# A change to a kernel

A Trainium2 kernel in raw Bass. Each change is traced through the code before it is run; then its result is given, and at the end why.

## The inputs

From the reference program:

~~~python
kernel_name = 'mk_adaln_d1_jaxref_r4_3fa73c'
~~~

The reference program's inputs, by name, type and shape:

~~~text
L0_attn_h_t: float32 [4, 1024, 256]
L0_attn_W_DQ: float32 [256, 32]
L0_attn_b_DQ: float32 [32]
L0_attn_W_UQ: float32 [32, 1024]
L0_attn_b_UQ: float32 [1024]
L0_attn_W_DKV: float32 [256, 32]
L0_attn_b_DKV: float32 [32]
L0_attn_W_UK: float32 [32, 1024]
L0_attn_b_UK: float32 [1024]
L0_attn_W_UV: float32 [32, 1024]
L0_attn_b_UV: float32 [1024]
L0_attn_W_QR: float32 [32, 256]
L0_attn_b_QR: float32 [256]
L0_attn_W_KR: float32 [256, 32]
L0_attn_b_KR: float32 [32]
L0_attn_W_O: float32 [1024, 256]
L0_attn_b_O: float32 [256]
L0_ffn_router_w: float32 [8, 256]
L0_ffn_w1: float32 [8, 256, 1024]
L0_ffn_b1: float32 [8, 1024]
L0_ffn_w2: float32 [8, 1024, 256]
L0_ffn_b2: float32 [8, 256]
L0_c: float32 [4, 256]
L0_wmod: float32 [256, 1536]
~~~

## The kernel

This version passes the check below. Parts that the changes do not touch are left out, as marked.

~~~python
from contextlib import ExitStack
import numpy as np
import concourse.bass as bass
from concourse import mybir
fp32 = mybir.dt.float32
fp16 = mybir.dt.float16
bf16 = mybir.dt.bfloat16
i32 = mybir.dt.int32
u32 = mybir.dt.uint32
ALU = mybir.AluOpType
ACT = mybir.ActivationFunctionType
AX = mybir.AxisListType
P = 128
B, S, D = 4, 1024, 256
H, DK, DC, DR = 8, 128, 32, 32
E, F = 8, 1024
N = B * S
CAP = -(-3 * N // (2 * E))
KD = D // P
ST = S // P
NT = N // P
SLOTS = E * CAP
ET = CAP // P
FT = F // P
# ... lines 25 to 31 left out
BLOCKS = E * ET
KRING = 4
def adaln_block(nc, h_t, W_DQ, b_DQ, W_UQ, b_UQ, W_DKV, b_DKV, W_UK, b_UK, W_UV, b_UV, W_QR, b_QR,
# ... lines 35 to 44 left out
    with ctx:
        def sem(name):
            return ctx.enter_context(nc.semaphore(name))
        def sb(scope, name, shape, dt=fp32):
            return scope.enter_context(nc.sbuf_tensor(name, shape, dt))
# ... lines 50 to 55 left out
        mod = sb(ctx, "mod", [P, B, 4, D])
        GA, SB_, CB, GB = range(4)
        proj = sb(ctx, "proj", [P, KD, D])
        attn_bias = sb(ctx, "attn_bias", [P, D])
# ... lines 60 to 68 left out
        token_parts = sb(ctx, "token_parts", [P, 2, NT], i32)
        x1 = sb(ctx, "x1", [P, NT, D])
# ... lines 71 to 77 left out
        inner = ExitStack()
        KA = sb(inner, "KA", [P, N], fp16)
        CQ = sb(inner, "CQ", [QROWS + 1, 2, N], fp16)
        KX = sb(inner, "KX", [QROWS + 1, KRING, S], fp16)
        VV = sb(inner, "VV", [P, NT, VP], fp16)
# ... lines 83 to 88 stand in the diff
        one = ExitStack()
        GROUP = 4
        NG = NT // GROUP
        xs = x1
        wk = sb(one, "wk", [P, KD, P])
        wq = sb(one, "wq", [P, KD, 3 * DC])
        bk = sb(one, "bk", [P, 1])
        bq = sb(one, "bq", [3 * DC, 1])
        uq = sb(one, "uq", [QROWS, H * DK])
        qr = sb(one, "qr", [QROWS, H, DR])
# ... lines 99 to 109 left out
        shiftT = sb(one, "shiftT", [P, 4, B])
        uqT = sb(one, "uqT", [P, H, P])
        ukvT = sb(one, "ukvT", [P, H, 2 * DC])
        G = sb(one, "G", [P, H, QROWS])
        stats = sb(one, "stats", [P, NT, 6])
        mv = sb(one, "mv", [P, NT, 2])
        vare = sb(one, "vare", [P, NT])
        rstd = sb(one, "rstd", [P, NT])
        nmr = sb(one, "nmr", [P, NT])
        xn = sb(one, "xn", [P, 4, GROUP, D])
# ... lines 120 to 126 stand in the diff
        v_ps = ps(one, "v_ps", [P, ST, P], fp16)
        x_in = [sem(f"x_in{g}") for g in range(NG)]
        rows_in = sem("rows_in")
        mod_w_in = sem("mod_w_in")
# ... lines 131 to 139 left out
        side_done = sem("side_done")
        prep = sem("prep")
        gate_steps = sem("gate_steps")
        gates_kept = sem("gates_kept")
        mod_in = sem("mod_in")
# ... lines 145 to 148 left out
        ln_xn = sem("ln_xn")
# ... lines 150 to 154 left out
        v_ready = sem("v_ready")
        v_done = sem("v_done")
        scaled = sem("scaled")
        gbias_done = sem("gbias_done")
# ... lines 159 to 164 stand in the diff
                def load(dst, src, sm):
                    sp.dma_start(dst, src).then_inc(sm, 16)
                def load_x(g):
                    load(xs[:, g * GROUP:(g + 1) * GROUP, :], x_tiles[:, g * GROUP:(g + 1) * GROUP, :], x_in[g])
# ... lines 169 to 188 left out
                sp.wait_ge(gate_steps, GATE_STEPS)
                sp.dma_start(kept_gates, gate_row[:].rearrange("b m d -> b (m d)")).then_inc(gates_kept, 16)
                sp.wait_ge(gates_kept, 16)
                sp.dma_start(mod[:].rearrange("p b m d -> p (b m d)"),
                             kept_gates.rearrange("(a b) n -> a (b n)", a=1).broadcast_to([P, B * 4 * D])).then_inc(mod_in, 16)
            @block.scalar
            def _(ac):
# ... lines 196 to 210 left out
                def normalise(g):
                    ac.wait_ge(ln_shift, g + 1)
                    if g >= 4:
                        ac.wait_ge(xT_ready, 2 * (g - 4) + 2)
                    for t in range(GROUP):
                        n = GROUP * g + t
                        nc.scalar.activation(xn[:, g % 4, t, :], xs[:, n, :], ACT.Identity, scale=rstd[:, n:n + 1],
                                             bias=nmr[:, n:n + 1]).then_inc(ln_xn, 1)
                def features(g):
# ... lines 220 to 225 left out
                    for k in range(KD):
                        ac.wait_ge(xT_ready, 2 * g + k + 1)
                        nc.scalar.activation(hT[:, b % 2, k, half * HALF:(half + 1) * HALF], t_ps[k][:],
                                             ACT.Identity, scale=shiftT[:, 2 + k, b:b + 1],
                                             bias=shiftT[:, k, b:b + 1]).then_inc(hT_ready, 1)
# ... lines 231 to 235 left out
                for b in range(B):
# ... lines 237 to 246 left out
                    nc.scalar.activation(CQ[0:3 * DC, 0, b * S:(b + 1) * S], q_ps[0:3 * DC, :], ACT.Identity,
                                         bias=bq[:]).then_inc(hi_done, 1)
# ... lines 249 to 296 left out
            def _(v):
# ... lines 298 to 312 left out
                def side_out(n):
# ... lines 314 to 317 left out
                    elif n == COLUMNS:
                        nc.vector.tensor_copy(shiftT[:, 0:2, :], bank[:, 0:2 * B].rearrange("p (m b) -> p m b", b=B)).then_inc(shift_done, 1)
                        nc.vector.tensor_scalar(shiftT[:, 2:4, :], bank[:, 2 * B:4 * B].rearrange("p (m b) -> p m b", b=B),
                                                1.0, None, ALU.add).then_inc(side_done, 1)
                    elif n < UQ:
                        m = 2 * (n - GATES)
                        nc.vector.tensor_copy(gate_row[:, m:m + 2, :], bank[0:B, :].rearrange("b (m d) -> b m d", m=2)).then_inc(side_done, 1)
                    elif n < UKV:
                        nc.vector.tensor_copy(uqT[:, 4 * (n - UQ):4 * (n - UQ) + 4, 0:QROWS],
                                              bank[:].rearrange("p (h c) -> p h c", h=4)[:, :, 0:QROWS]).then_inc(side_done, 1)
                    elif n == UKV:
                        nc.vector.tensor_copy(ukvT[:], bank[:].rearrange("p (h c) -> p h c", h=H)).then_inc(side_done, 1)
                    elif n < BIAS:
                        nc.vector.tensor_copy(proj[:, n - PROJ, :], bank[:, 0:D]).then_inc(side_done, 1)
                    elif n == BIAS:
                        nc.vector.tensor_copy(attn_bias[:], bank[:, 0:D]).then_inc(side_done, 1)
                    else:
                        i = n - FOLD
                        heads = slice(4 * i, 4 * i + 4)
                        nc.vector.tensor_scalar(G[:, heads, :], bank[:].rearrange("p (h c) -> p h c", h=4)[:, :, 0:QROWS],
                                                SCALE, None, ALU.mult).then_inc(side_done, 1)
                        v.wait_ge(side_done, n + 1)
# ... lines 340 to 342 left out
                def bound_gates():
                    v.wait_ge(side_done, UQ)
                    g = gate_row[:, 0:4:3, :]
                    nc.vector.tensor_scalar(sign[:], g, 0.0, 2.0, ALU.is_ge, ALU.mult).then_inc(gate_steps, 1)
                    nc.vector.scalar_tensor_tensor(size[:], g, -1.0, g, ALU.mult, ALU.max).then_inc(gate_steps, 1)
# ... lines 348 to 350 left out
                    nc.vector.scalar_tensor_tensor(g, sign[:], -1.0, g, ALU.add, ALU.mult).then_inc(gate_steps, 1)
                    nc.vector.tensor_scalar(gate_row[:, CB, :], gate_row[:, CB, :], 1.0, None, ALU.add).then_inc(gate_steps, 1)
                def keys_low(b):
                    at = slice(b * S, (b + 1) * S)
                    v.wait_ge(hi_done, 2 * b + 1)
                    nc.vector.scalar_tensor_tensor(KA[LR:P, at], k_ps[LR:P, :], bk[LR:P, :], KA[LR:P, at],
                                                   ALU.add, ALU.subtract).then_inc(lo_done, 1)
                def queries_low(b):
                    at = slice(b * S, (b + 1) * S)
                    v.wait_ge(hi_done, 2 * b + 2)
                    nc.vector.scalar_tensor_tensor(CQ[DC:2 * DC, 0, at], q_ps[DC:2 * DC, :], bq[DC:2 * DC, :],
                                                   CQ[DC:2 * DC, 0, at], ALU.add, ALU.subtract).then_inc(lo_done, 1)
                def take_values(b):
                    v.wait_ge(v_ready, b + 1)
                    tiles = slice(b * ST, (b + 1) * ST)
                    for low in range(2):
                        nc.vector.tensor_copy(VV[:, tiles, (1 - low) * DC:(2 - low) * DC],
                                              v_ps[:, :, low * LR:low * LR + DC]).then_inc(v_done, 1)
# ... lines 369 to 387 stand in the diff
                shift_of(0)
                spread(1)
                side_out(SHIFT)
# ... lines 391 to 404 left out
                nc.vector.tensor_copy(bvrep[:], cols[:, 88:96].unsqueeze(2).broadcast_to([P, H, P])).then_inc(cols_done, 1)
# ... lines 406 to 417 left out
                nc.vector.tensor_copy(block_of[:], iota_i[:, 2 * E + 1 + P:2 * E + 1 + P + BLOCKS])
# ... lines 419 to 422 left out
                side_out(PROJ + 1)
                shift_of(7)
                queries_low(1)
# ... lines 426 to 442 stand in the diff
                def turn(g):
                    te.wait_ge(ln_xn, GROUP * g + GROUP)
                    for k in range(KD):
# ... lines 446 to 449 left out
                        for t in range(GROUP):
# ... lines 451 to 473 left out
                def side(n):
                    bank = t_ps[2]
                    if n:
                        te.wait_ge(side_done, n)
# ... lines 478 to 599 left out
        with nc.Block() as block:
# ... lines 601 to 672 left out
            def _(ac):
# ... lines 674 to 679 left out
                def keys(n, f):
                    ac.wait_ge(k_ready, 2 * n + f + 1)
                    nc.scalar.activation(KX[0:QROWS, n % KRING, f * HALF:(f + 1) * HALF], side_ps[0:QROWS, :],
                                         ACT.Copy).then_inc(kh_done, 1)
                def out_of_psum(n):
# ... lines 685 to 688 left out
                    nc.scalar.activation(raw[:], acc_ps[:, :, DC:VC], ACT.Copy).then_inc(raw_done, 1)
# ... lines 690 to 699 left out
            def _(pool):
                def subtract(n, k):
                    pool.wait_ge(exp_done, (n * ST + k) * 2 + 2)
                    nc.gpsimd.tensor_tensor(prob_lo[:, k, :], prob[:, k, :], prob_top[:, k, :],
                                            ALU.subtract).then_inc(sub_pool, 1)
                def normalise(n):
                    b, h = n // H, n % H
                    pool.wait_ge(summed, n + 1)
# ... lines 708 to 713 stand in the diff
                        subtract(n, kk)
# ... lines 715 to 720 stand in the diff
                    v.wait_ge(smax_ready, (n * ST + j) * 2 + f + 1)
                    if j == 0 and f == 0 and n >= 2:
                        v.wait_ge(max_done, n - 1)
                    nc.vector.tensor_reduce(part_max[:, n % 2, j, f:f + 1], x_ps[((n * ST + j) * 2 + f) % 3][:],
# ... lines 725 to 730 left out
                def keys_low(n, f):
                    v.wait_ge(kh_done, 2 * n + f + 1)
                    at = KX[LR:QROWS - 1, n % KRING, f * HALF:(f + 1) * HALF]
                    nc.vector.tensor_tensor(at, side_ps[LR:QROWS - 1, :], at, ALU.subtract).then_inc(kl_done, 1)
                def add_halves(n):
# ... lines 736 to 739 left out
                    nc.vector.tensor_tensor(both[:], acc_ps[:, :, 0:DC], raw[:, :, 0:DC], ALU.add).then_inc(summed, 1)
# ... lines 741 to 754 left out
        w1f = sb(four, "w1f", [P, KD, F])
        w2f = sb(four, "w2f", [P, FT, D])
        w1h = sb(four, "w1h", [P, 2, KD, F], fp16)
        w1l = sb(four, "w1l", [P, 2, KD, F], fp16)
        w2h = sb(four, "w2h", [P, 2, FT, D], fp16)
        w2l = sb(four, "w2l", [P, 2, FT, D], fp16)
        w1_e = w1.rearrange("e (k p) f -> e p k f", p=P)
        w2_e = w2.rearrange("e (f p) d -> e p f d", p=P)
        w1_in = sem("w1_in")
        w2_in = sem("w2_in")
        w1_high = sem("w1_high")
        w2_high = sem("w2_high")
        w1_low = sem("w1_low")
        w2_low = sem("w2_low")
        tokens_out = sem("tokens_out")
        gates_out = [sem(f"gates_out{n}") for n in range(2)]
        rows_out = [sem(f"rows_out{b}") for b in range(B)]
        collected = sem("collected")
        xb_clear = sem("xb_clear")
        xb_in = [sem(f"xb_in{n}") for n in range(ET)]
# ... lines 775 to 778 left out
        def rows_of(e, s):
            nc.gpsimd.indirect_dma_start(
                out=xb[:, s, :], out_offset=None, in_=token_rows,
                in_offset=bass.IndirectOffsetOnAxis(ap=who(e, s), axis=0),
                bounds_check=N - 1, oob_is_err=False).then_inc(xb_in[s], 16)
        HS = 3 * ST
        three = ExitStack()
        stage = sb(three, "stage", [P, 2, KD, P])
        hs = sb(three, "hs", [P, HS, D])
        gb_row = sb(three, "gb_row", [P, 2, ST, D])
        hsT = sb(three, "hsT", [P, 2, KD, P])
        st3 = sb(three, "st3", [P, NT, 6])
# ... lines 791 to 796 stand in the diff
        ranked = sb(three, "ranked", [P, ST, E])
        best = sb(three, "best", [P, ST])
        onehot = sb(three, "onehot", [P, ST, E], fp16)
        seen = sb(three, "seen", [P, E])
        earlier = sb(three, "earlier", [P, E], fp16)
        picked = sb(three, "picked", [P, ST, E])
        pos = sb(three, "pos", [P, ST])
        start_of = sb(three, "start_of", [P, ST])
        kept = sb(three, "kept", [P, ST])
        slot_f = sb(three, "slot_f", [P, ST])
# ... lines 807 to 811 left out
        block_hot = sb(three, "block_hot", [P, ST, BLOCKS], fp16)
        token_hot = sb(three, "token_hot", [P, 2, ST, BLOCKS], fp16)
        lane_hot = sb(three, "lane_hot", [P, ST, P], fp16)
        oT_ps = [ps(three, f"oT_ps{n}", [P, KD, P]) for n in range(2)]
        a_ps = [ps(three, f"a_ps{n}", [P, HALF]) for n in range(2)]
        tr_ps = [ps(three, f"tr_ps{n}", [P, KD, P]) for n in range(2)]
        lp_ps = [ps(three, f"lp_ps{n}", [P, 3, ST, E]) for n in range(2)]
        table_f = sb(three, "table_f", [P, 2, BLOCKS])
        o_turned = sem("o_turned")
        staged = sem("staged")
        projected = sem("projected")
        x1_done = sem("x1_done")
        stat3 = sem("stat3")
# ... lines 825 to 832 stand in the diff
        logits = sem("logits")
        exps3 = sem("exps3")
        route = sem("route")
        pos_ready = sem("pos_ready")
        tabled = sem("tabled")
        weighted = sem("weighted")
        NROUTE = 22
# ... lines 840 to 846 stand in the diff
                    yield g, j, GROUP * g + j
        def routed_at(g):
            return g // 2 - 2 if g % 2 == 0 and g >= 4 else None
        def tabled_at(g):
            return g // 2 - 2 if g % 2 == 1 and g >= 5 else None
        with nc.Block() as block:
            @block.sync
            def _(sp):
                sp.dma_start(w1f[:], w1_e[0]).then_inc(w1_in, 16)
                sp.dma_start(w2f[:], w2_e[0]).then_inc(w2_in, 16)
                def gates(b):
                    sp.wait_ge(weighted, (b + 1) * ST)
                    sp.dma_start(tbuf_tiles[:, b * ST:(b + 1) * ST, D:2 * D], gb_row[:, b % 2, :, :]).then_inc(gates_out[b % 2], 16)
                for b in range(B):
                    tiles = slice(b * ST, (b + 1) * ST)
                    sp.wait_ge(x1_done, (b + 1) * ST)
                    sp.dma_start(out_tiles[:, tiles, :], x1[:, tiles, :]).then_inc(tokens_out, 16)
                    sp.dma_start(tbuf_tiles[:, tiles, 0:D], x1[:, tiles, :]).then_inc(tokens_out, 16)
                    if b >= 2:
                        gates(b - 2)
                    sp.wait_ge(modulated, (b + 1) * ST)
# ... lines 868 to 877 stand in the diff
                    ac.wait_ge(o_turned, n + 1)
# ... lines 879 to 888 stand in the diff
                        ac.wait_ge(logits, n - 1)
                    nc.scalar.activation(hsT[:, n % 2, :, :], tr_ps[n % 2][:], ACT.Copy).then_inc(turned_out, 1)
                def exponentials(b):
                    ac.wait_ge(route, b * NROUTE + R_BELOW)
                    if b:
                        ac.wait_ge(route, (b - 1) * NROUTE + R_TOTAL)
                    nc.scalar.activation(ex[:], below[:], ACT.Exp).then_inc(exps3, 1)
                def weight(n):
                    b = n // ST
                    ac.wait_ge(route, b * NROUTE + R_GATE)
                    if b >= 2:
                        ac.wait_ge(gates_out[b % 2], 16)
                    nc.scalar.activation(gb_row[:, b % 2, n % ST, :], mod[:, b, GB, :], ACT.Copy,
                                         scale=gate_of[:, n:n + 1]).then_inc(weighted, 1)
                stage_heads(0)
                for g, j, n in rounds():
                    if n + 1 < NT:
                        stage_heads(n + 1)
# ... lines 907 to 944 stand in the diff
                def residual(n):
                    v.wait_ge(projected, n + 1)
                    V.tensor_tensor(x1[:, n, :], a_ps[n % 2][:, 0:D], x1[:, n, :], ALU.add).then_inc(x1_done, 1)
                def spread(n):
                    v.wait_ge(x1_done, n + 1)
                    V.bn_stats(st3[:, n, :], x1[:, n, :]).then_inc(stat3, 1)
                def moments(n):
                    v.wait_ge(stat3, n + 1)
                    V.bn_aggr(mv3[:, n, :], st3[:, n, :]).then_inc(mean3, 1)
                def variances(g):
# ... lines 955 to 966 stand in the diff
                first_w = first_slot[:].unsqueeze(1).broadcast_to([P, ST, E])
                def choose(b):
                    lg_ps = lp_ps[b % 2][:, 0, :, :]
                    at = b * NROUTE
                    v.wait_ge(logits, (b + 1) * ST)
                    V.tensor_reduce(top[:], lg_ps, AX.X, ALU.max).then_inc(route, 1)
                    if b:
                        v.wait_ge(exps3, b)
                    v.wait_ge(route, at + 1)
                    V.tensor_tensor(below[:], lg_ps, wide(top[:]), ALU.subtract).then_inc(route, 1)
                    v.wait_ge(route, at + 2)
# ... lines 978 to 983 stand in the diff
                    V.tensor_tensor(onehot[:], rev_w, wide(best[:]), ALU.is_equal).then_inc(route, 1)
                    v.wait_ge(route, at + 5)
                    V.tensor_tensor(ranked[:], first_w, onehot[:], ALU.mult).then_inc(route, 1)
                    v.wait_ge(route, at + 6)
                    V.tensor_reduce(start_of[:], ranked[:], AX.X, ALU.add).then_inc(route, 1)
                def place(b):
                    at = b * NROUTE + 7
                    tiles = slice(b * ST, (b + 1) * ST)
                    v.wait_ge(pos_ready, b + 1)
                    V.tensor_tensor(picked[:], lp_ps[b % 2][:, 1, :, :], onehot[:], ALU.mult).then_inc(route, 1)
                    V.tensor_reduce(seen[:], onehot[:].rearrange("p t e -> p e t"), AX.X, ALU.add).then_inc(route, 1)
                    v.wait_ge(route, at + 1)
                    V.tensor_reduce(pos[:], picked[:], AX.X, ALU.add).then_inc(route, 1)
                    v.wait_ge(route, at + 2)
                    if b:
                        V.tensor_tensor(earlier[:], earlier[:], seen[:], ALU.add).then_inc(route, 1)
                    else:
                        V.tensor_copy(earlier[:], seen[:]).then_inc(route, 1)
# ... lines 1002 to 1007 stand in the diff
                    V.scalar_tensor_tensor(moved[:], slot_f[:], trash[:], kept[:], ALU.subtract, ALU.mult).then_inc(route, 1)
                    v.wait_ge(route, at + 7)
                    V.reciprocal(gate_of[:, tiles], total[:]).then_inc(route, 1)
                    v.wait_ge(route, at + 8)
                    V.tensor_scalar(to_slot[:], moved[:], trash[:], None, ALU.add).then_inc(route, 1)
                    v.wait_ge(route, at + 10)
# ... lines 1014 to 1029 stand in the diff
                    if b == 0:
                        V.tensor_scalar(table_f[:, 0, :], found, float(N), None, ALU.add).then_inc(collected, 1)
                    else:
                        v.wait_ge(collected, b)
                        to = table_f[:, b % 2, :] if b < B - 1 else slot_token[:]
                        V.tensor_tensor(to, found, table_f[:, (b - 1) % 2, :], ALU.add).then_inc(collected, 1)
                for g, j, n in rounds():
                    if n < NT:
# ... lines 1038 to 1059 stand in the diff
                def turn_heads(n):
                    if n >= 2:
                        te.wait_ge(staged, n - 1)
                    for k in range(KD):
# ... lines 1064 to 1079 left out
                def route_logits(n):
                    b, t = n // ST, n % ST
                    te.wait_ge(turned_out, n + 1)
                    if t == 0 and b >= 2:
                        te.wait_ge(route, (b - 1) * NROUTE)
                        te.wait_ge(collected, b - 1)
# ... lines 1086 to 1088 left out
                def positions(b):
                    te.wait_ge(route, b * NROUTE + R_ONEHOT)
# ... lines 1091 to 1099 left out
                def table(b):
                    te.wait_ge(route, b * NROUTE + R_TOKENS)
                    found = lp_ps[b % 2][:, 2, :, :].rearrange("p t e -> p (t e)")[:, 0:BLOCKS]
                    for t in range(ST):
                        for part in range(2):
                            last = mm(found, lane_hot[:, t, :], token_hot[:, part, t, :],
                                      start=t == 0 and part == 0, stop=t == ST - 1 and part == 1)
                    last.then_inc(tabled, 1)
                turn_heads(0)
                turn_heads(1)
                for g, j, n in rounds():
                    if n + 2 < NT:
                        turn_heads(n + 2)
                    if n < NT:
                        project(n)
                    if 0 <= n - TURN_LAG - 2 < NT:
# ... lines 1116 to 1125 stand in the diff
        b2w = sb(four, "b2w", [P, 2, D])
        xh = sb(four, "xh", [P, 2, KD * CAP], fp16)
        xl = sb(four, "xl", [P, 2, KD * CAP], fp16)
        act_f = sb(four, "act_f", [P, 3, CAP])
        act_h = sb(four, "act_h", [P, FT, CAP], fp16)
        act_l = sb(four, "act_l", [P, FT, CAP], fp16)
        tb = sb(four, "tb", [P, ET, 2 * D])
        yo = sb(four, "yo", [P, ET, D])
        NW = CAP // 2
        TURNS = KD * ET // 4
# ... lines 1136 to 1139 left out
        xt_ready = sem("xt_ready")
# ... lines 1141 to 1151 left out
        returned = [sem(f"returned{s}") for s in range(ET)]
        tb_clear = sem("tb_clear")
        with nc.Block() as block:
            @block.sync
            def _(sp):
                def offset_of(e):
                    if e >= 2:
                        sp.wait_ge(y_based, ET * (e - 1))
# ... lines 1160 to 1171 stand in the diff
            def _(pool):
                def fetch(e, s):
                    if e:
                        pool.wait_ge(y_whole, ET * (e - 1) + s + 1)
                    nc.gpsimd.indirect_dma_start(
                        out=tb[:, s, :], out_offset=None, in_=tbuf,
                        in_offset=bass.IndirectOffsetOnAxis(ap=who(e, s), axis=0),
                        bounds_check=N - 1, oob_is_err=False).then_inc(gathered, 16)
                def send(e, s):
                    pool.wait_ge(y_whole, ET * e + s + 1)
                    nc.gpsimd.indirect_dma_start(
# ... lines 1183 to 1202 stand in the diff
                    ac.wait_ge(xt_ready, TURNS * e + r + 1)
                    nc.scalar.activation(xh[:, e % 2, r * HALF:(r + 1) * HALF], xt_ps[(TURNS * e + r) % 2][:],
                                         ACT.Copy).then_inc(xh_done, 1)
                def gelu(e, f):
# ... lines 1207 to 1211 left out
                    nc.scalar.activation(act_f[:, i % 3, :].rearrange("p (n c) -> p n c", n=2), g_ps4[i % 2][:, :, 0:NW],
                                         ACT.Gelu, bias=b1T[:, e, f:f + 1]).then_inc(gelu_done, 1)
                def high(e, f):
                    i = FT * e + f
                    if e:
                        ac.wait_ge(y_ready, ET * e)
                    ac.wait_ge(gelu_done, i + 1)
                    nc.scalar.activation(act_h[:, f, :], act_f[:, i % 3, :], ACT.Copy).then_inc(act_high, 1)
                def up_weights_high(e):
                    ac.wait_ge(w1_in, 16 * (e + 1))
                    nc.scalar.activation(w1h[:, e % 2], w1f[:], ACT.Copy).then_inc(w1_high, 1)
# ... lines 1223 to 1228 stand in the diff
                    ac.wait_ge(gates_out[n], 16 * B // 2)
                for e in range(E):
                    gelu(e, 0)
                    for f in range(1, FT):
                        gelu(e, f)
                        high(e, f - 1)
                        if e == 0 and f == 4:
                            up_weights_high(1)
# ... lines 1237 to 1244 left out
            def _(v):
                V = nc.vector
                def rows_low(e, r):
                    at = slice(r * HALF, (r + 1) * HALF)
                    v.wait_ge(xh_done, TURNS * e + r + 1)
                    V.tensor_tensor(xl[:, e % 2, at], xt_ps[(TURNS * e + r) % 2][:], xh[:, e % 2, at],
                                    ALU.subtract).then_inc(xl_done, 1)
                def low(e, f):
                    i = FT * e + f
                    v.wait_ge(act_high, i + 1)
                    V.tensor_tensor(act_l[:, f, :], act_f[:, i % 3, :], act_h[:, f, :], ALU.subtract).then_inc(act_low, 1)
                def up_weights_low(e):
                    v.wait_ge(w1_high, e + 1)
                    V.tensor_tensor(w1l[:, e % 2], w1f[:], w1h[:, e % 2], ALU.subtract).then_inc(w1_low, 1)
                def down_weights_low(e):
                    v.wait_ge(w2_high, e + 1)
                    V.tensor_tensor(w2l[:, e % 2], w2f[:], w2h[:, e % 2], ALU.subtract).then_inc(w2_low, 1)
                def base(e, s):
# ... lines 1263 to 1268 left out
                    V.tensor_tensor(yo[:, s, :], y_ps[s % 2][:, 0:D], b2w[:, e % 2, :], ALU.add).then_inc(y_based, 1)
                def gate(e, s):
                    i = ET * e + s
                    if s == 0:
                        v.wait_ge(gathered, 16 * ET * (e + 1))
                    v.wait_ge(y_based, i + 1)
                    V.tensor_tensor(yo[:, s, :], yo[:, s, :], tb[:, s, D:2 * D], ALU.mult).then_inc(y_gated, 1)
                def whole(e, s):
# ... lines 1277 to 1284 stand in the diff
                    for f in range(FT):
                        low(e, f)
                        if f == (1 if e else 4) and e + 1 < E:
                            up_weights_low(e + 1)
# ... lines 1289 to 1291 left out
                    for s in range(ET):
# ... lines 1293 to 1300 left out
            def _(te):
                mm = nc.tensor.matmul
                def turn(e, r):
# ... lines 1304 to 1312 left out
                    last.then_inc(xt_ready, 1)
                def up(e, f):
                    u, i = e % 2, FT * e + f
                    if f == 0:
                        te.wait_ge(xl_done, TURNS * (e + 1))
                        te.wait_ge(w1_low, e + 1)
# ... lines 1319 to 1327 left out
                def down(e, s):
                    u, i = e % 2, ET * e + s
                    if s == 0:
                        te.wait_ge(w2_low, e + 1)
# ... lines 1332 to 1370 left out
~~~

## The check

Each version is built for the chip and then run in the instruction-level simulator with its race detector on. The run must end, and the outputs must be finite and agree with the reference within bounds. A version can fail by a data race, a semaphore race, a deadlock, NaN or inf, wrong values, a read of memory that it has not written, or a refusal by the build. The simulator fills memory that was never written with NaN and refuses most reads of bytes that still belong to an earlier tile. The race detector takes semaphore waits and drains, with what follows from them, as order. Queue order serves between TensorE's matmuls and transposes, except in the row-tile case below; on another engine it does not order a compute instruction's write after an earlier compute instruction's read, whatever the distance. It also counts as data races, when nothing orders them, two engines on one PSUM bank and 32-partition quadrant, reads included; two matmuls from different row tiles of one tiling mode into one bank and quadrant; and two Pool instructions in which different Q7 cores both read or both write the same 16 partitions, the cores being counted from each operand's start partition. A wait on an engine's compute instruction covers its earlier compute instructions. Most reads of SBUF or PSUM bytes last written under another tensor's name are refused, padding included.

## Change 1, to the kernel above

~~~diff
--- before.py
+++ after.py
@@ -83,6 +83,7 @@
         V32 = sb(inner, "V32", [P, NT, DC + 1])
         GH = sb(inner, "GH", [P, H, QROWS], fp16)
         GL = sb(inner, "GL", [P, H, QROWS], fp16)
+        gbias = sb(inner, "gbias", [P, D])
         mz = sb(inner, "mz", [P, 2, ST], fp16)
         latents = ExitStack()
         projb = latents.enter_context(nc.sbuf_tensor("projb", [P, B, KD, D], fp32, side="right"))
@@ -120,7 +121,6 @@
         hT = sb(one, "hT", [P, 2, KD, S])
         sign = sb(one, "sign", [B, 2, D])
         size = sb(one, "size", [B, 2, D])
-        gbias = sb(one, "gbias", [P, D])
         t_ps = [ps(one, f"t_ps{n}", [P, HALF]) for n in range(3)]
         k_ps = ps(one, "k_ps", [P, S])
         q_ps = ps(one, "q_ps", [P, S])
@@ -159,6 +159,15 @@
         biased = sem("biased")
         SHIFT, COLUMNS, GATES, UQ, UKV, PROJ, BIAS, FOLD, SIDE = 0, 1, 2, 4, 6, 7, 9, 10, 12
         GATE_STEPS = 5
+        def prepare(pool, b):
+            nc.gpsimd.tensor_tensor(projb[:, b, :, :], proj[:],
+                                    mod[:, b, GA, :].unsqueeze(1).broadcast_to([P, KD, D]), ALU.mult).then_inc(scaled, 1)
+            if b:
+                pool.wait_ge(biased, b)
+            nc.gpsimd.tensor_tensor(gbias[:], attn_bias[:], mod[:, b, GA, :], ALU.mult).then_inc(gbias_done, 1)
+            pool.wait_ge(gbias_done, b + 1)
+            nc.gpsimd.tensor_tensor(x1[:, b * ST:(b + 1) * ST, :], x1[:, b * ST:(b + 1) * ST, :],
+                                    gbias[:].unsqueeze(1).broadcast_to([P, ST, D]), ALU.add).then_inc(biased, 1)
         with nc.Block() as block:
             @block.sync
             def _(sp):
@@ -369,19 +378,6 @@
                     v.wait_ge(v_done, 3 * b + 1)
                     nc.vector.tensor_tensor(V32[:, tiles, 0:DC], v_ps[:, :, LR:LR + DC], VV[:, tiles, DC:2 * DC],
                                             ALU.add).then_inc(v_done, 1)
-                def prepare(b):
-                    if b == 0:
-                        v.wait_ge(mod_in, 16)
-                        v.wait_ge(side_done, BIAS + 1)
-                    nc.vector.tensor_tensor(projb[:, b, :, :], proj[:],
-                                            mod[:, b, GA, :].unsqueeze(1).broadcast_to([P, KD, D]), ALU.mult).then_inc(scaled, 1)
-                    if b:
-                        v.wait_ge(biased, b)
-                    nc.vector.tensor_tensor(gbias[:], attn_bias[:], mod[:, b, GA, :], ALU.mult).then_inc(gbias_done, 1)
-                    v.wait_ge(gbias_done, b + 1)
-                    v.wait_ge(ln_xn, (b + 1) * ST)
-                    nc.vector.tensor_tensor(x1[:, b * ST:(b + 1) * ST, :], x1[:, b * ST:(b + 1) * ST, :],
-                                            gbias[:].unsqueeze(1).broadcast_to([P, ST, D]), ALU.add).then_inc(biased, 1)
                 v.wait_ge(turned_rows, 1)
                 nc.vector.tensor_copy(cols[:], t_ps[0][:, 0:96]).then_inc(cols_done, 1)
                 spread(0)
@@ -426,17 +422,13 @@
                 take_values(1)
                 side_out(BIAS)
                 keys_low(2)
-                prepare(0)
                 queries_low(2)
                 side_out(FOLD)
                 side_out(FOLD + 1)
                 take_values(2)
-                prepare(1)
                 keys_low(3)
-                prepare(2)
                 queries_low(3)
                 take_values(3)
-                prepare(3)
             @block.tensor
             def _(te):
                 mm = nc.tensor.matmul
@@ -708,6 +700,8 @@
                     pool.wait_ge(inverse, n + 1)
                     nc.gpsimd.tensor_tensor(o_n[:, b * ST:(b + 1) * ST, h * DC:(h + 1) * DC], both[:],
                                             rsum[:].unsqueeze(2).broadcast_to([P, ST, DC]), ALU.mult).then_inc(norm_done, 1)
+                for b in range(B):
+                    prepare(pool, b)
                 for p, k in slots():
                     n, kk = scores_of(p, k)
                     if is_head(n) and kk in by_pool(n):
@@ -715,6 +709,7 @@
                     if k == 0 and is_head(p - 1):
                         normalise(p - 1)
                 normalise(HEADS - 1)
+                pool.wait_ge(biased, B)
             @block.vector
             def _(v):
                 def maxima(n, j, f):
@@ -791,6 +786,7 @@
         mv3 = sb(three, "mv3", [P, NT, 2])
         var3 = sb(three, "var3", [P, NT])
         rstd3 = sb(three, "rstd3", [P, NT])
+        nmr3 = sb(three, "nmr3", [P, NT])
         top = sb(three, "top", [P, ST])
         below = sb(three, "below", [P, ST, E])
         ex = sb(three, "ex", [P, ST, E])
@@ -825,8 +821,9 @@
         mean3 = sem("mean3")
         var3_done = sem("var3_done")
         rstd3_done = sem("rstd3_done")
-        centred = sem("centred")
-        divided = sem("divided")
+        shift3_done = sem("shift3_done")
+        normal3 = sem("normal3")
+        scaled3 = sem("scaled3")
         modulated = sem("modulated")
         turned = sem("turned")
         turned_out = sem("turned_out")
@@ -840,7 +837,7 @@
         R_BELOW, R_ONEHOT, R_TOTAL, R_GATE, R_TOKENS = 2, 5, 14, 16, 22
         GROUP = 4
         NG = NT // GROUP
-        SCALE_LAG, TURN_LAG, WEIGHT_LAG = 6, 8, 20
+        SCALE_LAG, TURN_LAG, WEIGHT_LAG = 6, 8, 22
         def rounds():
             for g in range(NG + 3):
                 for j in range(GROUP):
@@ -868,10 +865,6 @@
                     sp.dma_start(token_tiles[:, tiles, :], hs[:, b * ST % HS:b * ST % HS + ST, :]).then_inc(rows_out[b], 16)
                 for b in range(B - 2, B):
                     gates(b)
-                sp.wait_ge(w1_low, 1)
-                sp.dma_start(w1f[:], w1_e[1]).then_inc(w1_in, 16)
-                sp.wait_ge(w2_low, 1)
-                sp.dma_start(w2f[:], w2_e[1]).then_inc(w2_in, 16)
             @block.scalar
             def _(ac):
                 def stage_heads(n):
@@ -879,10 +872,12 @@
                     if n >= 2:
                         ac.wait_ge(projected, n - 1)
                     nc.scalar.activation(stage[:, n % 2, :, :], oT_ps[n % 2][:], ACT.Copy).then_inc(staged, 1)
-                def divide(n):
-                    ac.wait_ge(rstd3_done, n // GROUP + 1)
-                    ac.wait_ge(centred, n + 1)
-                    nc.scalar.activation(hs[:, n % HS, :], hs[:, n % HS, :], ACT.Copy, scale=rstd3[:, n:n + 1]).then_inc(divided, 1)
+                def normalise(n):
+                    ac.wait_ge(shift3_done, n // GROUP + 1)
+                    if n == HS:
+                        ac.wait_ge(rows_out[0], 16)
+                    nc.scalar.activation(hs[:, n % HS, :], x1[:, n, :], ACT.Identity, scale=rstd3[:, n:n + 1],
+                                         bias=nmr3[:, n:n + 1]).then_inc(normal3, 1)
                 def take_turned(n):
                     ac.wait_ge(turned, n + 1)
                     if n >= 2:
@@ -907,38 +902,33 @@
                     if 0 <= n - TURN_LAG - 1 < NT:
                         take_turned(n - TURN_LAG - 1)
                     if 0 <= n - SCALE_LAG < NT:
-                        divide(n - SCALE_LAG)
+                        normalise(n - SCALE_LAG)
                     if j == 1 and routed_at(g) is not None:
                         exponentials(routed_at(g))
                     if n - WEIGHT_LAG >= 0:
                         weight(n - WEIGHT_LAG)
                 for n in range(NT + 3 * GROUP - WEIGHT_LAG, NT):
                     weight(n)
-                ac.wait_ge(w1_in, 16)
-                nc.scalar.activation(w1h[:, 0], w1f[:], ACT.Copy).then_inc(w1_high, 1)
-                ac.wait_ge(w2_in, 16)
-                nc.scalar.activation(w2h[:, 0], w2f[:], ACT.Copy).then_inc(w2_high, 1)
             @block.gpsimd
             def _(pool):
                 def power(g):
                     at = slice(g * GROUP, (g + 1) * GROUP)
                     pool.wait_ge(var3_done, g + 1)
                     nc.gpsimd.tensor_tensor(rstd3[:, at], var3[:, at], minus_half[:, 0:GROUP], ALU.pow).then_inc(rstd3_done, 1)
-                def modulate(n):
-                    pool.wait_ge(divided, n + 1)
+                def multiply(n):
+                    pool.wait_ge(normal3, n + 1)
+                    nc.gpsimd.tensor_tensor(hs[:, n % HS, :], hs[:, n % HS, :], mod[:, n // ST, CB, :], ALU.mult).then_inc(scaled3, 1)
+                def add_shift(n):
+                    pool.wait_ge(scaled3, n + 1)
                     nc.gpsimd.tensor_tensor(hs[:, n % HS, :], hs[:, n % HS, :], mod[:, n // ST, SB_, :], ALU.add).then_inc(modulated, 1)
                 nc.gpsimd.memset(xb[:], 0.0).then_inc(xb_clear, 1)
                 for g, j, n in rounds():
                     if j == 0 and 0 < g <= NG:
                         power(g - 1)
                     if 0 <= n - SCALE_LAG < NT:
-                        modulate(n - SCALE_LAG)
-                pool.wait_ge(xb_clear, 1)
-                for b in range(B):
-                    pool.wait_ge(rows_out[b], 16)
-                pool.wait_ge(collected, B)
-                for s in range(ET):
-                    rows_of(0, s)
+                        multiply(n - SCALE_LAG)
+                    if 0 <= n - SCALE_LAG - 1 < NT:
+                        add_shift(n - SCALE_LAG - 1)
             @block.vector
             def _(v):
                 V = nc.vector
@@ -955,12 +945,10 @@
                     at = slice(g * GROUP, (g + 1) * GROUP)
                     v.wait_ge(mean3, (g + 1) * GROUP)
                     V.tensor_scalar(var3[:, at], mv3[:, at, 1], EPS, None, ALU.add).then_inc(var3_done, 1)
-                def centre(n):
-                    v.wait_ge(mean3, n + 1)
-                    if n == HS:
-                        v.wait_ge(rows_out[0], 16)
-                    V.scalar_tensor_tensor(hs[:, n % HS, :], x1[:, n, :], mv3[:, n, 0:1], mod[:, n // ST, CB, :],
-                                           ALU.subtract, ALU.mult).then_inc(centred, 1)
+                def shifts(g):
+                    at = slice(g * GROUP, (g + 1) * GROUP)
+                    v.wait_ge(rstd3_done, g + 1)
+                    V.scalar_tensor_tensor(nmr3[:, at], mv3[:, at, 0], -1.0, rstd3[:, at], ALU.mult, ALU.mult).then_inc(shift3_done, 1)
                 def wide(ap):
                     return ap.unsqueeze(2).broadcast_to([P, ST, E])
                 rev_w = rev[:].unsqueeze(1).broadcast_to([P, ST, E])
@@ -978,6 +966,8 @@
                     V.scalar_tensor_tensor(ranked[:], below[:], 0.0, rev_w, ALU.is_equal, ALU.mult).then_inc(route, 1)
                     v.wait_ge(route, at + 3)
                     V.tensor_reduce(best[:], ranked[:], AX.X, ALU.max).then_inc(route, 1)
+                def mark(b):
+                    at = b * NROUTE
                     if b:
                         v.wait_ge(pos_ready, b)
                     v.wait_ge(route, at + 4)
@@ -1002,6 +992,9 @@
                     v.wait_ge(route, at + 3)
                     V.tensor_scalar(kept[:], pos[:], float(CAP), None, ALU.is_le).then_inc(route, 1)
                     V.tensor_tensor(slot_f[:], pos[:], start_of[:], ALU.add).then_inc(route, 1)
+                def place_rest(b):
+                    at = b * NROUTE + 7
+                    tiles = slice(b * ST, (b + 1) * ST)
                     v.wait_ge(exps3, b + 1)
                     V.tensor_reduce(total[:], ex[:], AX.X, ALU.add).then_inc(route, 1)
                     v.wait_ge(route, at + 6)
@@ -1014,16 +1007,22 @@
                     V.tensor_single_scalar(block_at[:], to_slot[:], 7, ALU.logical_shift_right).then_inc(route, 1)
                     v.wait_ge(route, at + 11)
                     V.scalar_tensor_tensor(lane_at[:], block_at[:], -float(P), to_slot[:], ALU.mult, ALU.add).then_inc(route, 1)
+                def blocks(b):
+                    at = b * NROUTE + 7
+                    tiles = slice(b * ST, (b + 1) * ST)
+                    v.wait_ge(route, at + 11)
                     if b:
                         v.wait_ge(tabled, b)
                     V.tensor_tensor(block_hot[:], block_of[:].unsqueeze(1).broadcast_to([P, ST, BLOCKS]),
                                     block_at[:].unsqueeze(2).broadcast_to([P, ST, BLOCKS]), ALU.is_equal).then_inc(route, 1)
+                    v.wait_ge(route, at + 13)
+                    V.tensor_tensor(token_hot[:], block_hot[:].unsqueeze(1).broadcast_to([P, 2, ST, BLOCKS]),
+                                    token_parts[:, :, tiles].unsqueeze(3).broadcast_to([P, 2, ST, BLOCKS]), ALU.mult).then_inc(route, 1)
+                def lanes(b):
+                    at = b * NROUTE + 7
                     v.wait_ge(route, at + 12)
                     V.tensor_tensor(lane_hot[:], lane_of[:].unsqueeze(1).broadcast_to([P, ST, P]),
                                     lane_at[:].unsqueeze(2).broadcast_to([P, ST, P]), ALU.is_equal).then_inc(route, 1)
-                    v.wait_ge(route, at + 13)
-                    V.tensor_tensor(token_hot[:], block_hot[:].unsqueeze(1).broadcast_to([P, 2, ST, BLOCKS]),
-                                    token_parts[:, :, tiles].unsqueeze(3).broadcast_to([P, 2, ST, BLOCKS]), ALU.mult).then_inc(route, 1)
                 def collect(b):
                     found = lp_ps[b % 2][:, 2, :, :].rearrange("p t e -> p (t e)")[:, 0:BLOCKS]
                     v.wait_ge(tabled, b + 1)
@@ -1038,22 +1037,28 @@
                         residual(n)
                     if 0 < n <= NT:
                         moments(n - 1)
-                        centre(n - 1)
                     if j == 0 and 0 < g <= NG:
                         variances(g - 1)
                     if n < NT:
                         spread(n)
-                    if j == 1 and routed_at(g) is not None:
-                        choose(routed_at(g))
-                    if j == 3 and routed_at(g) is not None:
-                        place(routed_at(g))
-                    if j == 3 and tabled_at(g) is not None:
-                        collect(tabled_at(g))
+                    if j == 1 and 0 < g <= NG:
+                        shifts(g - 1)
+                    b = routed_at(g)
+                    if b is not None:
+                        if j == 0 and b:
+                            collect(b - 1)
+                        if j == 1:
+                            choose(b)
+                        if j == 2:
+                            mark(b)
+                    b = tabled_at(g)
+                    if b is not None:
+                        (place, place_rest, blocks, lanes)[j](b)
+                place(B - 1)
+                place_rest(B - 1)
+                blocks(B - 1)
+                lanes(B - 1)
                 collect(B - 1)
-                v.wait_ge(w1_high, 1)
-                V.tensor_tensor(w1l[:, 0], w1f[:], w1h[:, 0], ALU.subtract).then_inc(w1_low, 1)
-                v.wait_ge(w2_high, 1)
-                V.tensor_tensor(w2l[:, 0], w2f[:], w2h[:, 0], ALU.subtract).then_inc(w2_low, 1)
             @block.tensor
             def _(te):
                 mm = nc.tensor.matmul
@@ -1116,10 +1121,10 @@
                         route_logits(n - TURN_LAG - 2)
                     if 0 <= n - TURN_LAG < NT:
                         turn(n - TURN_LAG)
-                    if j == 2 and routed_at(g) is not None:
+                    if j == 3 and routed_at(g) is not None:
                         positions(routed_at(g))
-                    if j == 2 and tabled_at(g) is not None:
-                        table(tabled_at(g))
+                    if j == 0 and routed_at(g):
+                        table(routed_at(g) - 1)
                 table(B - 1)
         three.close()
         latents.close()
@@ -1160,12 +1165,13 @@
                     sp.dma_start(b2w[:, e % 2, :], b2[e:e + 1, :].broadcast_to([P, D])).then_inc(b2_in[e % 2], 16)
                 offset_of(0)
                 offset_of(1)
-                for e in range(2, E):
+                for e in range(1, E):
                     sp.wait_ge(w1_low, e)
                     sp.dma_start(w1f[:], w1_e[e]).then_inc(w1_in, 16)
                     sp.wait_ge(w2_low, e)
                     sp.dma_start(w2f[:], w2_e[e]).then_inc(w2_in, 16)
-                    offset_of(e)
+                    if e >= 2:
+                        offset_of(e)
                 for s in range(ET):
                     sp.wait_ge(returned[s], 16 * E)
             @block.gpsimd
@@ -1183,20 +1189,32 @@
                         out=out_rows, out_offset=bass.IndirectOffsetOnAxis(ap=who(e, s), axis=0),
                         in_=yo[:, s, :], in_offset=None,
                         bounds_check=N - 1, oob_is_err=False).then_inc(returned[s], 16)
+                pool.wait_ge(xb_clear, 1)
+                for b in range(B):
+                    pool.wait_ge(rows_out[b], 16)
+                pool.wait_ge(collected, B)
+                for s in range(ET):
+                    rows_of(0, s)
                 nc.gpsimd.memset(tb[:], 0.0).then_inc(tb_clear, 1)
+                pool.wait_ge(xt_ready, TURNS)
+                for s in range(ET):
+                    rows_of(1, s)
                 pool.wait_ge(tb_clear, 1)
                 pool.wait_ge(tokens_out, 16 * 2 * B)
                 for n in range(2):
                     pool.wait_ge(gates_out[n], 16 * B // 2)
+                for s in range(ET):
+                    fetch(0, s)
                 for e in range(E):
-                    for s in range(ET):
-                        fetch(e, s)
-                    if e + 1 < E:
-                        pool.wait_ge(xt_ready, TURNS * (e + 1))
+                    if e + 2 < E:
+                        pool.wait_ge(xt_ready, TURNS * (e + 2))
                         for s in range(ET):
-                            rows_of(e + 1, s)
+                            rows_of(e + 2, s)
                     for s in range(ET):
                         send(e, s)
+                    if e + 1 < E:
+                        for s in range(ET):
+                            fetch(e + 1, s)
             @block.scalar
             def _(ac):
                 def rows_high(e, r):
@@ -1223,6 +1241,8 @@
                 def down_weights_high(e):
                     ac.wait_ge(w2_in, 16 * (e + 1))
                     nc.scalar.activation(w2h[:, e % 2], w2f[:], ACT.Copy).then_inc(w2_high, 1)
+                up_weights_high(0)
+                down_weights_high(0)
                 for r in range(TURNS):
                     rows_high(0, r)
                 for n in range(2):
@@ -1277,8 +1297,10 @@
                     i = ET * e + s
                     v.wait_ge(y_gated, i + 1)
                     V.tensor_tensor(yo[:, s, :], yo[:, s, :], tb[:, s, 0:D], ALU.add).then_inc(y_whole, 1)
+                up_weights_low(0)
                 for r in range(TURNS):
                     rows_low(0, r)
+                down_weights_low(0)
                 for n in range(2):
                     v.wait_ge(gates_out[n], 16 * B // 2)
                 for e in range(E):
~~~

### Trace

1. Hunks in order.
 - `gbias` moves from scope `one` to `inner`.
 - `prepare` becomes a Pool helper touching `projb`, `gbias`, `x1`, `scaled`, `gbias_done` and `biased`. VectorE's `prepare` and its four calls go.
 - Block two's Pool runs `prepare(pool, b)` for four batches, then ends on `pool.wait_ge(biased, B)`.
 - Block three: `nmr3` and the semaphores `shift3_done`, `normal3`, `scaled3` replace `centred` and `divided`. `WEIGHT_LAG` is 22. Expert 0's weight splits leave the block. ScalarE normalises, and Pool multiplies and then adds.
 - Routing is split into `choose`, `mark`, `place`, `place_rest`, `blocks` and `lanes`. `table` and `positions` move by rounds.
 - Block four: it takes the weight splits, the `rows_of(0, s)` gathers, and a row gather two experts ahead.

2. Waits removed with VectorE's `prepare`: `v.wait_ge(mod_in, 16)`, `v.wait_ge(side_done, BIAS + 1)`, `v.wait_ge(ln_xn, (b + 1) * ST)`. Each protected an operand that Pool now reads.
 - `proj` and `attn_bias` are written by VectorE in block one. The Pool read is in the second block, so the boundary between engine programs stands between them.
 - The ScalarE reads of `xs` (alias of `x1`) in block one are likewise engine work before that boundary.
 - `mod` is different: its writer is a DMA.

3. Does anything order the DMA into `mod` before Pool's read? The writer is `sp.dma_start(mod[:]...).then_inc(mod_in, 16)`, SP's last instruction in block one, since `@block.scalar` follows it directly. SP does not wait for its completion. The earlier `sp.wait_ge(gates_kept, 16)` covers only the store to `kept_gates`. The Trainium skill's DMA page says that data has landed only when the full completion increment has arrived, and that SDMA engines run independently of the issuing sequencer. SP going idle, or reaching a barrier, therefore says nothing about these bytes.

4. The new reader in block two is `nc.gpsimd.tensor_tensor(projb[:, b, :, :], proj[:], mod[:, b, GA, :]...)`. For b=0 no wait precedes it in `prepare`. The Pool program opens with `def subtract` and `def normalise`, then `for b in range(B): prepare(pool, b)`. For b=1 there is `biased >= 1`, and `gbias_done >= 1` came before that. Both are incremented by Pool itself. No printed line waits on `mod_in`, and the sole printed wait was deleted. Parts of block one's Pool and VectorE programs are left out, so a second wait there cannot be ruled out. The old `if b == 0: v.wait_ge(mod_in, 16)` reads as the first wait before the first use.

5. Do other DMAs that cross a block keep explicit waits? `w1_in` is issued in block three and waited on by `up_weights_high(0)` in block four. `tokens_out`, `gates_out` and `rows_out` are all waited on by Pool in block four. The code nowhere prints a line that treats a block end as completion of a DMA. The suspicion stands.

6. Rest of `prepare`. `gbias` is rewritten after `biased >= b`, so the previous reader has finished. `gbias_done >= b+1` precedes the read. All operands are SBUF starting at partition 0, legal for Pool, with each core on its own partitions. Pool's last wait, `biased >= 4`, covers the earlier multiplies too.

7. Normalisation. For group 0, `variances(0)` and `power(0)` run at round 4, `shifts(0)` at round 5 and `normalise(0)` at round 6. A middle tile, n=16, needs `shifts(4)` at round 21 and runs at round 22. Tile 31 runs at round 37, after `shifts(7)` at round 33. At n=24 ScalarE writes `hs` slot 0 after `rows_out[0] >= 16`. `take_turned(21)` has already implied that TensorE finished turning tile 0. Multiply then add is ordered by `scaled3 >= n+1`, and the add at lag 7 precedes the turn at lag 8.

8. Route counts: `choose` makes 1 to 4 and `mark` 5 to 7. `place` makes offsets 1 to 6 from at=7, and `place_rest` 7 to 12. `blocks` makes 13 and 14, `lanes` 15, and 7+15=22 equals `NROUTE`. `R_TOTAL` 14 is 7+7 and `R_GATE` 16 is 7+9. `table` waits for 22, so swapping `token_hot` and `lane_hot` is harmless.

9. Rounds for batch 0: `route_logits(7)` and `choose(0)` at 17, `mark(0)` at 18, `positions(0)` at 19, `place(0)` at 20, `place_rest(0)` at 21, `weight(0)` at 22, `lanes(0)` at 23. `table(0)` and `collect(0)` are at 24, and `route_logits(16)`, needing `collected >= 1`, is at 26. For batch 3, `choose(3)` is at 41 with logits 32 available, `positions(3)` at 43, and its tail follows the loop. Weights 22 to 31 also follow it. No cycle appears here.

10. Rewrites: `blocks(b)` waits on `tabled >= b` before reusing the hot tensors. `choose(b)` waits on route at+1, beyond every earlier batch's reads of `block_at` and `lane_at`. `exponentials(b)` waits for the previous `R_TOTAL`. TensorE's reuse of the `lp_ps` banks stays behind `route` and `collected`.

11. Block four overlays scope `three`. `b2w` has 2 KiB, the size of `stage`, whose readers are engines only. `xh` and `xl` follow where `hs` was, but their writers need `xt_ready`, which depends on the gathers after all `rows_out` waits. `tb` is cleared after those same Pool waits. Expert 0's splits wait on `w1_in` and `w2_in`, and SP reloads `w1f` and `w2f` only after `w1_low >= 1` and `w2_low >= 1`.

12. Gather order: `rows_of(1, s)` waits on `xt_ready >= TURNS`, so expert 0's rows were consumed. At e=0, `fetch(0, s)` precedes the wait for 2*TURNS and `send`. At e=7 neither a gather of rows nor a fetch remains. `fetch(e+1, s)` still waits for `y_whole`. TensorE's turn placement is left out, but nothing printed makes turning e+1 depend on `send(e)`.

13. Weighing. The routing and block-four changes close on printed lines. The open fault is Pool's read of `mod[:, 0, GA, :]` against SP's broadcast DMA, whose completion nothing printed awaits. It is met at the start of block two, and in time the data will probably have landed, so values would be right while the detector finds no order. The forecast is a data race on `mod`. The remaining doubt is a wait in an omitted part, or a block end that also covers DMAs.

Verdict before the run: it fails with a data race (chance of passing: 30 in 100).

### Result

The version failed with a data race.

~~~text
RaceCondition: Single-core race (core 0)
READ(mod) without proper synchronization with prior op WRITE(mod) that updates mod_in to 16, but this READ only waited on mod_in >= 0. The prior op is SDMA packets on HWDGE queue of SP (qSPDynamicHW) engines 0,1,2,3,4,5,6,7,8,9,10,11,12,13,14,15 (#26 on engine 0).
Prior Instruction I-80 :  SP DMACopy wait:S[gates_kept]>=16 out=[dt.float32@mod_set:[[4096, 128], [1, 4096]]] in=[dt.float32@kept_gates_set:[[0, 128], [1, 4096]]] queue=qSPDynamicHW mode=Copy oob_is_err=True cce_op=AluOpType.bypass single_packet=False ant_dge_precooked=True  update:S[mod_in]+=16
Current Instruction I-8951 :  PL TensorTensor out=[dt.float32@projb_set:[[2048, 128], [1, 512]]] in=[dt.float32@proj_set:[[512, 128], [1, 512]], dt.float32@mod_set:[[4096, 128], [0, 2], [1, 256]]] op=AluOpType.mult  update:S[scaled]++1
~~~

## Trying a fix

Steps 3 and 4 found this fault. I-80 is SP's broadcast DMA into `mod`, raising `mod_in` to 16; I-8951 is Pool's `projb` multiply for batch 0, which knows only `mod_in >= 0`. Pool needs the deleted wait for 16 before its first `prepare`.

~~~diff
--- before.py
+++ after.py
@@ -701,4 +701,5 @@
                     nc.gpsimd.tensor_tensor(o_n[:, b * ST:(b + 1) * ST, h * DC:(h + 1) * DC], both[:],
                                             rsum[:].unsqueeze(2).broadcast_to([P, ST, DC]), ALU.mult).then_inc(norm_done, 1)
+                pool.wait_ge(mod_in, 16)
                 for b in range(B):
                     prepare(pool, b)
~~~

One wait before the loop orders all four batches' reads of `mod` after the full completion count. The DMA is already issued in block one and depends on nothing in block two, so the wait can close no cycle and takes no space. Later readers of `mod` stand behind Pool's last wait and the block end. The remaining risk is a second fault in block three or four that the early stop hid; the trace found none there. Chance of passing: 85 in 100.

The patched version passed the check.

The run confirms that one wait for `mod_in` before Pool's loop leaves no race in the simulator; the patched version was not run on a chip. The patch cures the fault. It orders the DMA before the first read and adds no more than that. No part of the change is given up. The same wait at the end of SP's first program would likely serve too; that was not run.

## Why change 1 failed

The deciding rule is on the Trainium skill's DMA page: the data has landed only once the full increment of 16 has arrived. For this DMA of SP, the engines' own progress says nothing of it. Before the change VectorE's `prepare(0)` opened with that wait, and the three later batches followed it.

A chip would be exposed too: nothing there orders the landing before Pool's read. Whether stale bytes would actually be read is a matter of timing and was not run.

The trace in hindsight. The forecast was right, and steps 3 and 4 decided it. Step 4 left open a wait in omitted Pool or VectorE lines, and step 5 rested on the absence of any printed line treating a block end as DMA completion; the message closes both. The patched version supports, in the simulator only, the closures of steps 2 and 6 to 12, including the dropped waits on `side_done` and `ln_xn`, whose producers are engine instructions of the earlier block. Step 12 also leaned on TensorE lines left out.

To carry over. When work moves to another engine in a later block, list the waits deleted with it and ask of each whether its producer is an engine instruction or a DMA. If it is a DMA of SP, as here, order the first moved access after a wait for its full semaphore increment; that wait may stand on any engine, as long as the access is ordered after it.
